# A change to a kernel

A Trainium2 kernel in raw Bass. Each change is traced through the code before it is run; then its result is given, and at the end why.

## The inputs

From the reference program:

~~~python
kernel_name = 'mk_audio_tower_d1_tok_audfeat512_r4_236433'
~~~

The reference program's inputs, by name, type and shape:

~~~text
x: float32 [16, 64, 750]
L0_tok_w1: float32 [202, 808]
L0_tok_b1: float32 [808]
L0_tok_w2: float32 [808, 128]
L0_tok_b2: float32 [128]
L0_attn_W_qkv: float32 [128, 1536]
L0_attn_W_out: float32 [512, 128]
L0_attn_b_out: float32 [128]
L0_ffn_Wr: float32 [128, 8]
L0_ffn_W1: float32 [8, 128, 512]
L0_ffn_b1: float32 [8, 512]
L0_ffn_W2: float32 [8, 512, 128]
L0_ffn_b2: float32 [8, 128]
~~~

## The kernel

This version passes the check below. Parts that the changes do not touch are left out, as marked.

~~~python
import math
from contextlib import ExitStack
import numpy as np
import concourse.bass as bass
from concourse import mybir
ds = bass.ds
class Tally:
    def __init__(self, sem):
        self.sem, self.base, self.k = sem, 0, 0
    def up(self, n=1):
        self.k += n
        return self.base + self.k
    def now(self):
        return self.base + self.k
    def enter(self, i, start, per):
        self.start, self.per, self.outer = start, per, self.base + self.k
        self.base, self.k = self.outer + (i - start) * per, 0
    def leave(self, trips):
        assert self.k == self.per, (self.k, self.per)
        self.base, self.k = self.outer + trips * self.per, 0
class Counts:
    def __init__(self, sems):
        self.t = {n: Tally(s) for n, s in sems.items()}
    def up(self, name, n=1):
        return self.t[name].up(n)
    def job(self, s):
        return s, self.t[f"slot{s}"].up()
    def enter(self, i, start, per):
        self.loop = per
        for n, k in per.items():
            self.t[n].enter(i, start, k)
    def leave(self, trips):
        for n in self.loop:
            self.t[n].leave(trips)
PLAN = [("score", 4), ("turn", 0), ("out", 1), ("turn", 1), ("relu", 2), ("score", 5), ("mix", 0),
# ... lines 36 to 41 left out
NO_JOB = ("mix", "relu", "relu next", "columns", "real imaginary", "magnitudes", "half phases",
          "every hidden")
BEFORE = ("hid", "emb", "col1", "qk", "v", "next", "relu next")
AFTER = (("out", 1), ("col2", 0), ("logit", 0))
FIRST = [("first", 0), ("first", 3), ("first", 2), ("first", 1), ("magnitudes", 2), ("emb", 0)]
START = [("columns", 3), ("half phases", 1), ("col1", 0), ("real imaginary", 3), ("qk", 0),
# ... lines 48 to 50 left out
END = [("out", 1), ("every hidden", 0), ("col2", 0), ("logit", 0)]
STEPS = [("residual", 1), ("second norm", 0), ("largest", 2), ("thresholds", 2), ("largest", 3), ("settle", 2),
         ("thresholds", 3), ("largest", 0), ("settle", 3), ("thresholds", 0),
         ("largest", 1), ("settle", 0), ("thresholds", 1), ("residual", 0), ("settle", 1), ("first norm", 0)]
STEPS_BEFORE = tuple((s, d) for s in ("largest", "thresholds", "settle") for d in (0, 1))
STEPS_AFTER = (("residual", 1), "second norm")
def steps(skip=()):
    return [(step, n) for step, n in STEPS
            if not (skip and (AFTER[0] in skip and (step in STEPS_AFTER or (step, n) in STEPS_AFTER)
                              or "next" in skip and (step, n) in STEPS_BEFORE
                              or "emb" in skip and step == "first norm"))]
# ... lines 62 to 75 left out
def per_round(rounds):
    n = {f"slot{s}": 0 for s in range(4)}
    at = 0
    for kind, k in PLAN:
        if kind not in NO_JOB:
            n[f"slot{at % 3}"] += rounds
            at += 1
        elif kind == "mix" and k % 4 == 0:
            n["slot3"] += rounds
    return n
def audio_tower(nc, x, tok_w1, tok_b1, tok_w2, tok_b2, w_qkv, w_out, b_out, w_r, e_w1, e_b1, e_w2, e_b2,
                cos_c, sin_c, out):
    f32, bf16, i32 = mybir.dt.float32, mybir.dt.bfloat16, mybir.dt.int32
    ALU, ACT, AX = mybir.AluOpType, mybir.ActivationFunctionType, mybir.AxisListType
    RMAX, RADD = bass.bass_isa.ReduceOp.max, bass.bass_isa.ReduceOp.add
    P = 128
    B, CH, T = x.shape
    PATCH = 200
    S = -(-T // PATCH)
    BINS = PATCH // 2 + 1
    HALF = PATCH // 2
    HID = tok_w1.shape[1]
    D = tok_w2.shape[1]
    MT = HID // P
    MR = HID - MT * P
    DH = 64
    HALVES = ((0, MR), (DH, DH + MR))
    ROWS = B * CH
    PARTS = ROWS * S // 1024
    NTOK = ROWS * S
    NT = NTOK // P
    G = NTOK // 512
    SEQ = NTOK // B
    HEADS = 8
    INNER = HEADS * DH
    E = w_r.shape[1]
    F = e_w1.shape[2]
    GE = E - 1
    CAP = min(1024, NTOK)
    CT = CAP // P
    EPS = 1e-5
    TINY = 1e-36
    SIGN, PI_BITS = -2147483648, 0x40490FDB
    LOWEST = -3.0e38
    rows2 = nc.dram_tensor("rows2", (NTOK, D), f32, kind="Internal").ap()
    plane = [nc.dram_tensor(f"plane{e}", (NTOK, D), f32, kind="Internal").ap() for e in range(GE)]
    ctx = ExitStack()
    with ctx:
        def sb(name, shape, dt=f32):
            return ctx.enter_context(nc.sbuf_tensor(name, shape, dt))
# ... lines 126 to 190 left out
        NS = 8
# ... lines 192 to 226 left out
        JB = 8
        BITS = 30
# ... lines 229 to 232 left out
        pr = cut([P, E, NT])
        seg32 = cut([P, E, NT])
        sel = cut([P, E, NT], bf16)
# ... lines 236 to 263 left out
        NZ = 2
        z = [cut([P, NT, D]) for i in range(NZ)]
        every_y = z[1]
        every_w = cut([P, NT])
# ... lines 268 to 288 left out
        ps = [ctx.enter_context(nc.psum_tensor(f"ps{i}", [P, 1024], f32)) for i in range(4)]
# ... lines 290 to 303 left out
        sems = {n: None if n.startswith("slot") and n[4:].isdigit() else ctx.enter_context(nc.semaphore(n))
                for n in names}
        block = ctx.enter_context(nc.Block())
        def layernorm(v, c, tiles, to, between):
# ... lines 308 to 313 left out
            v.drain()
            v.tensor_scalar(var_eps[:, :], mv[:, :, 1], EPS, None, ALU.add).then_inc(sems["ve_ok"], 1)
            between()
            v.wait_ge(sems["rstd_ok"], c.up("rstd_ok"))
# ... lines 318 to 322 left out
        def _(sp):
# ... lines 324 to 327 left out
            def part_in(i):
                sp.wait_ge(sems["fold_used"], i + 1)
                sp.dma_start(x_cur[:, :, 0:T], xr[i * (2 * P):(i + 1) * (2 * P), :].rearrange("(t p) n -> p t n", p=P))\
                    .then_inc(sems["x_in"], 16)
# ... lines 332 to 360 left out
            def rows_out(t):
                sp.wait_ge(sems["xn2_ok"], c.up("xn2_ok"))
                sp.dma_start(rows2[ds(t * 512, 512), :].rearrange("(j p) d -> p j d", p=P),
                             xn2[:, :, :]).then_inc(sems["rows_out"], 16)
# ... lines 365 to 376 left out
            def weights_in(e):
                p = e % 2
                sp.wait_ge(sems["ew_used"], e + 1)
                sp.dma_start(ew1[p][:, :], e_w1[e, :, :]).then_inc(sems[f"ew_in{p}"], 16)
                sp.dma_start(ew2[p][:, :, :], e_w2[e, :, :].rearrange("(k f) d -> f k d", f=P))\
                    .then_inc(sems[f"ew_in{p}"], 16)
                sp.dma_start(eb1[p][:, :], e_b1[e, :].rearrange("(k f) -> f k", f=P),
                             allow_slow_non_contiguous=True).then_inc(sems[f"ew_in{p}"], 16)
                sp.dma_start(eb2[p][:, :], e_b2[e, :].partition_broadcast(P)).then_inc(sems[f"ew_in{p}"], 16)
            def scattered(e):
                sp.wait_ge(sems[f"y_out{e % 2}"], (e // 2 + 1) * (16 * CT))
            for e in range(2):
                weights_in(e)
            for e in range(2, GE):
                weights_in(e)
            for e in range(GE - 2, GE):
                scattered(e)
                if e < GE - 1:
                    sp.dma_start(z[0][:, :, :], plane[e].rearrange("(p j) d -> p j d", p=P)).then_inc(sems["z_in0"], 16)
            last = plane[GE - 1].rearrange("(p j) d -> p j d", p=P)
            for q in range(4):
                rows = slice(q * NT // 4, (q + 1) * NT // 4)
# ... lines 399 to 405 left out
        def _(g):
# ... lines 407 to 424 left out
            g.engine_nop().then_inc(sems["const"], 1)
            def power():
                g.wait_ge(sems["ve_ok"], c.up("ve_ok"))
                g.tensor_tensor(rstd[:, :], var_eps[:, :], minus_half[:, :], ALU.pow)\
                    .then_inc(sems["rstd_ok"], 1)
            def anymore(d):
                g.wait_ge(sems["more_ok"], c.up("more_ok"))
                g.sem_inc(sems["pool_held"], 1)
                g.tensor_reduce(more_all[0:1, d, :], more[:, d, :], AX.C, ALU.max)\
                    .then_inc(sems["anymore_ok"], 1)
            def attention_round(skip=()):
                for step, n in steps(skip):
                    if step in ("first norm", "second norm"):
                        power()
                    elif step == "thresholds":
                        anymore(n)
            power()
            anymore(0)
            anymore(1)
            power()
            attention_round(AFTER)
            with g.Fori(0, G // 2 - 2) as r:
                c.enter(r, 0, {"ve_ok": 4, "more_ok": 8})
                for _ in range(2):
                    attention_round()
                c.leave(G // 2 - 2)
            attention_round()
            attention_round(("hid", "emb"))
            attention_round(BEFORE)
            power()
            g.wait_ge(sems["every_w_in"], 64)
            left = vb2
            for n in range(3):
                g.tensor_copy(vb2_part[n][:, :], left[:, :])
                g.drain()
                if n < 2:
                    g.tensor_tensor(vb2_left[:, :], left[:, :], vb2_part[n][:, :], ALU.subtract)
                    left = vb2_left
                    g.drain()
            g.tensor_tensor(vb2_sum[:, :], vb2_part[0][:, :], ident[0:3, 0:1].to_broadcast([3, D]), ALU.mult)
            for n in range(1, 3):
                g.tensor_tensor(vb2_part[n][:, :], vb2_part[n][:, :], ident[0:3, n:n + 1].to_broadcast([3, D]), ALU.mult)
                g.drain()
                g.tensor_tensor(vb2_sum[:, :], vb2_sum[:, :], vb2_part[n][:, :], ALU.add)
                g.drain()
            g.memset(vb2_one[:, :], 1.0)
            g.drain()
            g.engine_nop().then_inc(sems["b2_ok"], 1)
            g.wait_ge(sems["mx_in"], 1)
            g.partition_all_reduce(all_max[:, :], lg_max[:, :], P, RMAX).then_inc(sems["mx_ok"], 1)
            g.wait_ge(sems["sm_in"], 1)
            g.partition_all_reduce(all_sum[:, :], ex_sum[:, :], P, RADD).then_inc(sems["sm_ok"], 1)
            g.wait_ge(sems["ex_ok"], 1)
            g.tensor_copy(vals[:, :, :, 0], iota_r[:, 0:NT].unsqueeze(1).to_broadcast([P, E, NT]))
            g.tensor_copy(vals[:, :, :, 1], iota_p[:, :].unsqueeze(1).to_broadcast([P, E, NT]))
            g.wait_ge(sems["round_ok"], 1)
            g.tensor_tensor(rest[:, :, :], pr[:, :, :], vals[:, :, :, 2], ALU.subtract).then_inc(sems["rest_ok"], 1)
            g.wait_ge(sems["round_ok"], 2)
            g.tensor_tensor(vals[:, :, :, 4], rest[:, :, :], vals[:, :, :, 3], ALU.subtract)
            g.drain()
            g.engine_nop().then_inc(sems["vals_ok"], 1)
            g.wait_ge(sems["rows_out"], 16 * G + 1)
            def gather(e, p, half=range(CT)):
                g.wait_ge(sems["slots_ok"], e + 1)
                g.wait_ge(sems["xg_used"], e + 1)
                g.sem_inc(sems["pool_held"], 1)
                for s in half:
                    g.indirect_dma_start(xg[p][:, s, :], None, rows2[:, :],
                                         bass.IndirectOffsetOnAxis(ap=gather_at[p][:, s:s + 1], axis=0))\
                        .then_inc(sems[f"xg_in{p}"], 16)
            def scatter(e):
                p = e % 2
                g.wait_ge(sems["y_ok"], e * 2 + 1)
                g.sem_inc(sems["pool_held"], 1)
                for s in range(CT):
                    if s == CT // 2:
                        if e:
                            g.wait_ge(sems[f"y_out{1 - p}"], ((e - 1) // 2 + 1) * (16 * CT))
                            g.sem_inc(sems["y_free"], 1)
                        if 0 < e < GE - 1:
                            if e == 1:
                                g.wait_ge(sems["every_ok"], 1)
                                g.sem_inc(sems["pool_held"], 1)
                            else:
                                g.wait_ge(sems["acc"], (e - 1) * 16)
                                g.sem_inc(sems["pool_held"], 1)
                            g.dma_start(h[:, :, :].rearrange("p j d -> p (j d)"),
                                        plane[e - 1].rearrange("(p j) d -> p (j d)", p=P), accum_op=ALU.add,
                                        max_dma_last_dim=8192).then_inc(sems["acc"], 16)
                        g.wait_ge(sems["y_ok"], e * 2 + 2)
                        g.sem_inc(sems["pool_held"], 1)
                    g.indirect_dma_start(plane[e][:, :], bass.IndirectOffsetOnAxis(ap=add_at[p][:, s:s + 1], axis=0),
                                         y[p][:, s, :], None).then_inc(sems[f"y_out{p}"], 16)
            g.sem_inc(sems["y_free"], 2)
            for e in range(4):
                gather(e, e % 2)
            g.wait_ge(sems["planes_in"], 16 * (GE - 1))
            for e in range(GE - 4):
                scatter(e)
                gather(e + 4, e % 2)
            for e in range(GE - 4, GE):
                scatter(e)
            g.engine_nop().then_inc(sems["issued"], 1)
        @block.scalar
        def _(a):
            c = Counts(sems)
            a.dma_start(cosb[:, :], cos_c).then_inc(sems["basis_in"], 16)
            a.dma_start(sinb[:, :], sin_c).then_inc(sems["basis_in"], 16)
            def filled(job):
                a.wait_ge(sems[f"full{job[0]}"], job[1])
            def empty(job, dst, cols, func=ACT.Copy, **kw):
                filled(job)
                s = job[0]
                a.activation(dst, ps[s][:, 0:cols], func, **kw).then_inc(sems[f"free{s}"], 1)
            def every_gelu(i, part, job):
                filled(job)
                s = job[0]
                for q in range(2):
                    m = part * 2 + q
                    last = a.activation(vh[i % 2][:, m, :], ps[s][:, q * 512:(q + 1) * 512], ACT.Gelu,
                                        bias=vb1[:, m:m + 1])
                last.then_inc(sems[f"free{s}"], 1)
            def columns(i):
                for s, (k, dst) in enumerate(((BINS, even_t), (HALF - 1, odd_t))):
                    filled(c.job(s))
                    for t in range(2):
                        last = a.activation(
                            dst[:, t * 512:(t + 1) * 512].rearrange("k (r s) -> k s r", s=S),
                            ps[s][0:k, t * 512:(t + 1) * 512].rearrange("k (s r) -> k s r", s=S), ACT.Copy)
                    last.then_inc(sems[f"free{s}"], 1)
            def real_imaginary(i):
                if i > 1:
                    a.wait_ge(sems["ratio_ok"], i - 1)
                filled(c.job(2))
                a.activation(re[i % 2][:, :], ps[2][0:BINS, :], ACT.Copy)
                a.drain().then_inc(sems["re_ok"], 1)
                filled(c.job(3))
                a.activation(im[i % 2][:, :], ps[3][0:BINS, :], ACT.Identity, bias=zero[0:BINS, :])
                a.drain().then_inc(sems["im_ok"], 1)
                a.activation(re_sq[:, :], ps[2][0:BINS, :], ACT.Square).then_inc(sems["free2"], 1)
                a.activation(im_sq[:, :], ps[3][0:BINS, :], ACT.Square).then_inc(sems["free3"], 1)
                a.drain().then_inc(sems["sq_ok"], 1)
            def magnitudes(i):
                a.wait_ge(sems["msq_ok"], i + 1)
                a.activation(f_mag[:, i * 1024:(i + 1) * 1024], mag_sq[:, :], ACT.Sqrt).then_inc(sems["mag_ok"], 1)
            def half_phases(i):
                a.wait_ge(sems["ratio_ok"], i + 1)
                for t in (2 * i, 2 * i + 1):
                    a.activation(f_ang[:, t * 512:(t + 1) * 512], f_ang[:, t * 512:(t + 1) * 512], ACT.Arctan)\
                        .then_inc(sems["atan_ok"], 1)
            a.wait_ge(sems["zero_ok"], 1)
            columns(0)
            real_imaginary(0)
            columns(1)
            magnitudes(0)
            real_imaginary(1)
            columns(2)
            half_phases(0)
            magnitudes(1)
# ... lines 584 to 586 left out
            def attention_round(t, p, plan=PLAN, skip=()):
                for kind, n, job in walk(c, plan, skip):
                    if kind in ("first", "hid"):
                        filled(job)
                        for m in range(2 * n, min(2 * n + 2, MT)):
                            last = a.activation(hid[:, m, :], ps[job[0]][:, m % 2 * 512:(m % 2 + 1) * 512],
                                                ACT.Gelu, bias=b1c[:, m:m + 1])
                        if 2 * n == MT:
                            for r0, r1 in HALVES:
                                last = a.activation(hid_r[r0:r1, :], ps[job[0]][r0:r1, 0:256],
                                                    ACT.Gelu, bias=b1c[r0:r1, MT:MT + 1])
                        last.then_inc(sems[f"free{job[0]}"], 1)
                    elif kind == "emb":
                        filled(job)
                        a.activation(emb[:, :].rearrange("p (b n) -> p b n", b=2),
                                     ps[job[0]][:, :].rearrange("p (b n) -> p b n", b=2)[:, :, 0:2 * D], ACT.Copy)\
                            .then_inc(sems[f"free{job[0]}"], 1)
                    elif kind == "out":
                        empty(job, att[n][:, :], 2 * D)
                    elif kind == "logit":
                        filled(job)
                        a.activation(lg[:, :, ds((t - 1) * 4, 4)].rearrange("p e j -> p j e"),
                                     ps[job[0]][:, 0:4 * E].rearrange("p (j e) -> p j e", e=E), ACT.Copy)\
                            .then_inc(sems[f"free{job[0]}"], 1)
                    elif kind == "columns":
                        columns(n)
                    elif kind == "real imaginary":
                        real_imaginary(n)
                    elif kind == "magnitudes":
                        magnitudes(n)
                    elif kind == "half phases":
                        half_phases(n)
                    elif kind == "every hidden":
                        a.wait_ge(sems["every_w_in"], 64)
                        every_gelu(0, 0, job)
                    elif kind == "col1":
                        empty(job, xcur[:, :], 512)
                    elif kind == "col2":
                        empty(job, x2_all[:, ds((t - 1) * 512, 512)], 512)
                    elif kind == "qk":
                        empty(job, qk[1 - p][:, 2 * n:2 * n + 2, :].rearrange("p a n -> p (a n)"), 1024,
                              scale=DH ** -0.5 if n < 2 else 1.0)
                    elif kind == "v":
                        empty(job, v_sb[1 - p][:, 2 * n:2 * n + 2, :].rearrange("p a n -> p (a n)"), 1024)
                    elif kind in ("score", "next"):
                        empty(job, sc[n][:, :, :].rearrange("p a n -> p (a n)"), 1024)
                    elif kind in ("relu", "relu next"):
                        a.wait_ge(sems["tau_ok"], (t + 1 if kind == "relu next" else t) * 4 + (n // 2 + 1))
                        for r in range(4):
                            a.activation(prob[n % 2][:, r, :], sc[n][:, r, :], ACT.Relu,
                                         bias=minus_tau[:, n // 2, n % 2 * 4 + r:n % 2 * 4 + r + 1])
                        a.drain().then_inc(sems["relu_ok"], 1)
                    elif kind == "turn":
                        empty(job, prob_t[n % 2][:, :, :].rearrange("p a n -> p (a n)"), 1024)
                    elif kind == "mix" and n % 4 == 3:
                        empty(c.heads, o_t[:, :, :].rearrange("p a n -> p (a n)"), 1024)
            attention_round(-1, 1, FIRST)
# ... lines 644 to 654 left out
            a.wait_ge(sems["ex_in"], 1)
            a.activation(pr[:, :, :], lg[:, :, :], ACT.Exp).then_inc(sems["ex_ok"], 1)
            def halved(n, part, ok):
                a.wait_ge(sems[ok], 1)
                a.activation(half16[:, :, :], part[:, :, :], ACT.Copy)
                a.drain()
                a.activation(vals[:, :, :, 2 + n], half16[:, :, :], ACT.Copy)
                a.drain().then_inc(sems["round_ok"], 1)
            def every_out(i):
                empty(c.job(2), every_y[:, i * 4:(i + 1) * 4, :].rearrange("p j d -> p (j d)"), 512)
            halved(0, pr, "pr_ok")
            every_gelu(0, 1, c.job(3))
            every_gelu(1, 0, c.job(2))
            every_gelu(1, 1, c.job(1))
            every_out(0)
            every_gelu(2, 0, c.job(3))
            every_gelu(2, 1, c.job(1))
            halved(1, rest, "rest_ok")
            every_out(1)
            every_gelu(3, 0, c.job(3))
            every_gelu(3, 1, c.job(1))
            every_out(2)
            every_gelu(4, 0, c.job(3))
            every_gelu(4, 1, c.job(1))
            every_out(3)
            every_gelu(5, 0, c.job(3))
            every_gelu(5, 1, c.job(1))
            every_out(4)
            c.up("slot3", 1)
            every_gelu(6, 0, c.job(3))
            every_gelu(6, 1, c.job(1))
            every_out(5)
            a.drain().then_inc(sems["every_y_ok"], 1)
            c.up("slot0", BITS // 2 + 2)
            def expert_columns():
                empty(c.job(2), xg_t[:, :], 1024)
            def expert_gelus(n, p):
                a.wait_ge(sems[f"ew_in{p}"], (n + 1) * 64)
                for m in range(F // P):
                    empty(c.job(m % 2), eh[:, m, :], 1024, ACT.Gelu, bias=eb1[p][:, m:m + 1])
            expert_columns()
            expert_gelus(0, 0)
            expert_columns()
            c.up("slot3", 2)
            every_gelu(7, 0, c.job(3))
            every_gelu(7, 1, c.job(1))
            every_out(6)
            every_out(7)
            a.drain().then_inc(sems["every_y_ok"], 1)
            for e in range(1, GE):
                expert_gelus(e // 2, e % 2)
                if e + 1 < GE:
                    expert_columns()
        @block.tensor
        def _(t_):
            c = Counts(sems)
            mm = nc.tensor.matmul
            def slot(job):
                c.hidden.pop(job[0], None)
                t_.wait_ge(sems[f"free{job[0]}"], job[1])
                return ps[job[0]]
            def emptied(job):
                t_.wait_ge(sems[f"free{job[0]}"], job[1] + 1)
            def done(job, ins):
                ins.then_inc(sems[f"full{job[0]}"], 1)
            c.hidden = {}
            c.every = {}
            t_.sem_inc(sems["xg_used"], 2)
            t_.wait_ge(sems["const"], 1)
            def spectrum():
# ... lines 725 to 732 left out
                for s, basis, cols in ((2, cosb, even_t), (3, sinb, odd_t)):
# ... lines 734 to 738 left out
                    done(jobs[s], last)
            def every_hidden(i, part, job=None):
                job = job or c.job((2 if i == 1 else 3) if part == 0 else (1 if i else 3))
                c.every[i, part] = job
                o = slot(job)
                for q in range(2):
                    m = part * 2 + q
                    last = mm(o[:, q * 512:(q + 1) * 512], vw1[:, m * P:(m + 1) * P],
                              x2_all[:, i * 512:(i + 1) * 512], start=True, stop=True)
                done(job, last)
            def every_out(i, half):
                if half == 0:
                    if i == 0:
                        t_.wait_ge(sems["b2_ok"], 1)
                    for part in range(2):
                        emptied(c.every[i, part])
                    c.every_o = c.job(2)
                    slot(c.every_o)
                    mm(ps[2][:, 0:512].rearrange("p (j d) -> p j d", d=D), vb2_one[:, :],
                       vb2_sum[:, :].unsqueeze(1).to_broadcast([3, 4, D]), start=True, stop=False)
                for j in (0, 1) if half == 0 else (2, 3):
                    for k in range(F // P):
                        last = mm(ps[2][:, j * D:(j + 1) * D], vh[i % 2][:, k, j * P:(j + 1) * P], vw2[:, k, :],
                                  start=False, stop=(j == 3 and k == F // P - 1))
                if half == 1:
                    done(c.every_o, last)
# ... lines 765 to 904 left out
            def total(n, masks):
                job = c.job(0)
                o = slot(job)
                for k, mask in enumerate(masks):
                    t_.wait_ge(sems["cnt_in"], n + (k + 1))
                    rows = o[:, k * E * JB:(k + 1) * E * JB].rearrange("p (r j) -> p r j", j=JB)
                    for j in range(0, NT, JB):
                        last = mm(rows, ones[:, :], mask[:, :, j:j + JB], start=(j == 0), stop=(j + JB == NT))
                done(job, last)
# ... lines 914 to 944 left out
            def ranks(n, m):
                t_.wait_ge(sems["rk_in"], n + 1)
                job = c.job(0)
                o = slot(job)
                if m is eq:
                    rows = o[:, E * NT:E * (NT + JB)].rearrange("p (r j) -> p r j", j=JB)
                    for j in range(0, NT, JB):
                        mm(rows, ones[:, :], gt[:, :, j:j + JB], start=(j == 0), stop=(j + JB == NT))
                mm(o[:, 0:E * NT], not_before[:, :], m[:, :, :].rearrange("p e j -> p (e j)"), start=True, stop=True)
                done(job, mm(o[:, 512:512 + E * NT], ones[:, :], m[:, :, :].rearrange("p e j -> p (e j)"),
                             start=True, stop=True))
            ranks(0, eq)
            every_out(3, 1)
            ranks(1, sel)
            every_hidden(5, 0)
            every_hidden(5, 1)
            every_out(4, 0)
            def expert_slots(e, quarters=None):
                if quarters is None:
                    t_.wait_ge(sems["hot_ok"], e + 1)
                job = c.job(3)
                o = slot(job)
                for j in range(NT):
                    if quarters is not None and j % (NT // 4) == 0:
                        t_.wait_ge(sems["hot_quarter"], quarters + j // (NT // 4) + 1)
                    last = mm(o[:, 0:5 * CT], lo_hot[:, j, :], hi_val[:, j, :, :].rearrange("p v s -> p (v s)"),
                              start=(j == 0), stop=(j == NT - 1))
                done(job, last)
            def expert_columns(n, p):
                t_.wait_ge(sems[f"xg_in{p}"], (n + 1) * (16 * CT))
                job = c.job(2)
                o = slot(job)
                for s in range(CT):
                    last = nc.tensor.transpose(o[:, s * P:(s + 1) * P], xg[p][:, s, :], ident[:, :])
                done(job, last)
                return job
            def columns_used(job):
                emptied(job)
                t_.sem_inc(sems["xg_used"], 1)
            def expert_hidden(n, p, ahead=None):
                t_.wait_ge(sems[f"ew_in{p}"], (n + 1) * 64)
                jobs = []
                for m in range(F // P):
                    jobs.append(c.job(m % 2))
                    o = slot(jobs[-1])
                    for q in range(CAP // 512):
                        last = mm(o[:, q * 512:(q + 1) * 512], ew1[p][:, m * P:(m + 1) * P],
                                  xg_t[:, q * 512:(q + 1) * 512], start=True, stop=True)
                    done(jobs[-1], last)
                    if m == 1 and ahead is not None:
                        expert_slots(ahead)
                return jobs
            def expert_out(p, hidden):
                for job in hidden:
                    emptied(job)
                job = c.job(3)
                o = slot(job)
                for s in range(CT):
                    for k in range(F // P):
                        last = mm(o[:, s * D:(s + 1) * D], eh[:, k, s * P:(s + 1) * P], ew2[p][:, k, :],
                                  start=(k == 0), stop=(k == F // P - 1))
                    if s + 1 == CT // 2:
                        last.then_inc(sems["out_half"], 1)
                done(job, last)
            expert_slots(0, quarters=0)
            every_out(4, 1)
            every_hidden(6, 0)
            expert_slots(1, quarters=4)
            every_hidden(6, 1)
            every_out(5, 0)
            every_out(5, 1)
            columns_used(expert_columns(0, 0))
            hidden = expert_hidden(0, 0, 2)
            columns = expert_columns(0, 1)
            every_hidden(7, 0)
            every_hidden(7, 1)
            every_out(6, 0)
            expert_slots(3)
            every_out(6, 1)
            columns_used(columns)
            expert_out(0, hidden)
            every_out(7, 0)
            every_out(7, 1)
            for e in range(1, GE):
                hidden = expert_hidden(e // 2, e % 2)
                if e + 1 < GE:
                    columns = expert_columns((e + 1) // 2, (e + 1) % 2)
                    if e + 3 < GE:
                        expert_slots(e + 3)
                    columns_used(columns)
                expert_out(e % 2, hidden)
        @block.vector
        def _(v):
            c = Counts(sems)
            def filled(job):
                v.wait_ge(sems[f"full{job[0]}"], job[1])
                return ps[job[0]]
            def emptied(job):
                v.wait_ge(sems[f"free{job[0]}"], job[1] + 1)
            def free(job, ins):
                ins.then_inc(sems[f"free{job[0]}"], 1)
            v.sem_inc(sems["ew_used"], 2)
            v.wait_ge(sems["const"], 1)
            v.memset(x_cur[:, :, T:S * PATCH], 0.0)
# ... lines 1049 to 1052 left out
            def fold(i):
                xv = x_cur[:, :, :].rearrange("p t (s n) -> p (t s) n", n=PATCH)
                if i:
                    for s in range(2):
                        v.wait_ge(sems[f"full{s}"], i)
                v.wait_ge(sems["x_in"], (i + 1) * 16)
                v.tensor_copy(even[:, :, 0:BINS:HALF], xv[:, :, 0:BINS:HALF])
                v.tensor_tensor(even[:, :, 1:HALF], xv[:, :, 1:HALF], xv[:, :, PATCH - 1:HALF:-1], ALU.add)\
                    .then_inc(sems["fold"], 1)
                v.tensor_tensor(odd[:, :, :], xv[:, :, 1:HALF], xv[:, :, PATCH - 1:HALF:-1], ALU.subtract)\
                    .then_inc(sems["fold"], 1)
                v.drain().then_inc(sems["fold_used"], 1)
            def features(groups):
                for t in groups:
                    v.wait_ge(sems["atan_ok"], t + 1)
                    fa = f_ang[:, t * 512:(t + 1) * 512]
                    v.scalar_tensor_tensor(fa, fa, 2.0, f_cor[t // 2][:, t % 2 * 512:(t % 2 + 1) * 512],
                                           ALU.mult, ALU.add).then_inc(sems["feat_ok"], 1)
            def squares(i):
                r, m = re[i % 2], im[i % 2]
# ... lines 1073 to 1076 left out
                v.wait_ge(sems["re_ok"], i + 1)
                v.scalar_tensor_tensor(f_cor[i], r[:, :], 0.0, pi_im[:, :], ALU.is_lt, ALU.mult)
                v.wait_ge(sems["sq_ok"], i + 1)
                if i:
# ... lines 1081 to 1083 left out
            def ratios(i):
                part = slice(i * 1024, (i + 1) * 1024)
                r, m = re[i % 2], im[i % 2]
                v.wait_ge(sems["mag_ok"], i + 1)
                v.scalar_tensor_tensor(den[:, :].bitcast(i32), r[:, :].bitcast(i32), SIGN,
                                       f_mag[:, part].bitcast(i32), ALU.bitwise_and, ALU.bitwise_or)
                v.drain()
                v.tensor_tensor(den[:, :], den[:, :], r[:, :], ALU.add)
                v.drain()
                v.reciprocal(den[:, :], den[:, :])
                v.drain()
                v.tensor_tensor(f_ang[:, part], m[:, :], den[:, :], ALU.mult).then_inc(sems["ratio_ok"], 1)
            def largest(d, jobs, heads=(0, 1)):
                for u in heads:
                    emptied(jobs[u])
                v.sem_inc(sems["held"], 1)
                if 0 in heads:
                    v.drain()
                for r in range(4 * heads[0], 4 * heads[-1] + 4):
                    v.max(top[d % 2][:, r, 0:8], sc[2 * d + r // 4][:, r % 4, :])
# ... lines 1104 to 1132 left out
                v.sem_inc(sems["held"], 1)
# ... lines 1134 to 1185 left out
            def go_on():
                return v.value_load(go[0:1, 0:1], min_val=0, max_val=1) > 0
            def rest_of_refinement(d):
                newton(d)
                with v.If(go_on()):
                    newton(d)
                    with v.If(go_on()):
                        with v.Fori(0, 24):
                            with v.If(go_on()):
                                newton(d)
                            v.drain()
                        v.drain()
                v.drain()
            settled = Tally(None)
            def settle(d, more_follow):
                v.wait_ge(sems["anymore_ok"], c.up("anymore_ok"))
                v.sem_inc(sems["held"], 1)
# ... lines 1203 to 1214 left out
                nc.switch_bb(f"settled{n}")
                v.tensor_scalar(minus_tau[:, d, :], tau[:, d, :], -1.0, None, ALU.mult).then_inc(sems["tau_ok"], 1)
            def attention_round(t, skip=(), last=False):
                jobs = {(k, n): job for k, n, job in walk(c, PLAN, skip)}
                mine = steps(skip)
                closing = [n for step, n in mine if step == "settle"][-1]
                if not ahead:
                    ahead.append(v.mark_branch_hint_location())
                def pair(n):
                    kind, u = ("next", 2 * n) if n < 2 else ("score", 2 * n)
                    return [jobs[kind, u], jobs[kind, u + 1]]
                begun = None
                for (step, n), (following, after) in zip(mine, mine[1:] + [(None, None)]):
                    if step == "largest":
                        largest(n, pair(n), (1,) if n == begun else (0, 1))
                    elif step == "thresholds" and following == "largest":
                        begun = after
                        laced_thresholds(n, after, pair(after)[0])
                    elif step == "thresholds":
                        thresholds(n)
                    elif step == "settle":
                        settle(n, n != closing or not last)
                    elif step == "residual":
                        residual(jobs["out", n], t - n, n)
                    elif step == "second norm":
                        begun = 2
                        second_norm(t - 1, lambda: largest(2, pair(2), (0,)))
                    elif step == "first norm":
                        first_norm(jobs["emb", 1], t + 2)
            def residual(job, t, b):
                emptied(job)
                tiles = h[:, ds(t * 4 + 2 * b, 2), :]
                v.tensor_tensor(tiles, tiles, att[b][:, :].rearrange("p (j d) -> p j d", d=D), ALU.add)
            def first_norm(job, t):
                tiles = emb[:, :].rearrange("p (j d) -> p j d", d=D)
                emptied(job)
                v.sem_inc(sems["held"], 1)
                def kept():
                    v.tensor_tensor(h[:, ds(t * 4, 4), :], tiles, bob[:, :].unsqueeze(1).to_broadcast([P, 4, D]), ALU.add)
                layernorm(v, c, tiles, xn, kept).then_inc(sems["xn_ok"], 1)
            def second_norm(t, between):
                v.wait_ge(sems["rows_out"], t * 16 + 1)
                v.sem_inc(sems["held"], 1)
                layernorm(v, c, h[:, ds(t * 4, 4), :], xn2, between).then_inc(sems["xn2_ok"], 1)
# ... lines 1259 to 1316 left out
            v.drain()
            v.tensor_scalar(var_eps[:, :], mv[:, :, 1], EPS, None, ALU.add).then_inc(sems["ve_ok"], 1)
            v.wait_ge(sems["rows_out"], (G - 1) * 16 + 1)
            v.sem_inc(sems["held"], 1)
# ... lines 1321 to 1332 left out
            def over_tokens(m):
                return m[:, :].unsqueeze(2).to_broadcast([P, E, NT])
            def flat(m):
                return m[:, :, :].rearrange("p e j -> p (e j)")
# ... lines 1337 to 1340 left out
            v.wait_ge(sems["ex_ok"], 1)
            v.tensor_reduce(ex_sum[:, :], pr[:, :, :], AX.X, ALU.add).then_inc(sems["sm_in"], 1)
            v.wait_ge(sems["sm_ok"], 1)
            v.reciprocal(all_sum[:, :], all_sum[:, :])
            v.drain()
            v.tensor_tensor(pr[:, :, :], pr[:, :, :], over_tokens(all_sum), ALU.mult).then_inc(sems["pr_ok"], 1)
            def add_up(counts, rows):
                v.tensor_reduce(counts, ps[0][:, 0:rows * JB].rearrange("p (r j) -> p r j", j=JB), AX.X, ALU.add)\
                    .then_inc(sems["free0"], 1)
# ... lines 1350 to 1379 left out
            def ranks(mask):
                v.drain().then_inc(sems["rk_in"], 1)
                filled(c.job(0))
                if mask is eq:
                    v.tensor_reduce(above_thr[:, :], ps[0][:, E * NT:E * (NT + JB)].rearrange("p (r j) -> p r j", j=JB),
                                    AX.X, ALU.add)
                v.tensor_tensor_scan(flat(rank), flat(seg32), ps[0][:, 512:512 + E * NT], 0.0, ALU.mult, ALU.add)
                v.drain()
                if mask is eq:
                    v.tensor_scalar(wanted[:, :], above_thr[:, :], -1.0, float(CAP), ALU.mult, ALU.add)
                v.tensor_tensor(flat(rank), flat(rank), ps[0][:, 0:E * NT], ALU.add).then_inc(sems["free0"], 1)
                v.drain()
# ... lines 1392 to 1407 left out
            v.sem_inc(sems["held"], 1)
            def compared(j0, j1):
                for j in range(j0, j1):
                    v.tensor_scalar(lo_hot[:, j, :], iota_b[:, :], lo_e[:, j:j + 1], None, ALU.is_equal)
            def one_hots(e, first=False, quarters=False):
                v.tensor_copy(lo_e[:, :], lo_f[:, ds(e, 1), :].rearrange("p e j -> p (e j)"))
                v.drain()
                hi = hi_f[:, ds(e, 1), :].rearrange("p e j -> p (e j)")
                va = vals[:, ds(e, 1), :, :].rearrange("p e j n -> p (e j) n")
                if not first and not quarters:
                    compared(0, NT)
                v.tensor_tensor(hi_hot[:, :, :], iota_r[:, 1:CT + 1].unsqueeze(1).to_broadcast([P, NT, CT]),
                                hi.unsqueeze(2).to_broadcast([P, NT, CT]), ALU.is_equal)
                v.drain()
                v.tensor_tensor(hi_val[:, :, :, :], hi_hot[:, :, :].unsqueeze(2).to_broadcast([P, NT, 5, CT]),
                                va.unsqueeze(3).to_broadcast([P, NT, 5, CT]), ALU.mult)
                for q in range(4 if quarters else 0):
                    compared(q * NT // 4, (q + 1) * NT // 4)
                    v.drain().then_inc(sems["hot_quarter"], 1)
                for q in range(4 if first else 0):
                    rows = slice(q * NT // 4, (q + 1) * NT // 4)
                    v.tensor_tensor(lo_hot[:, rows, :], iota_b[:, :].unsqueeze(1).to_broadcast([P, NT // 4, P]),
                                    lo_e[:, rows].unsqueeze(2).to_broadcast([P, NT // 4, P]), ALU.is_equal)
                    v.drain().then_inc(sems["hot_quarter"], 1)
                v.drain().then_inc(sems["hot_ok"], 1)
            def slots(n, p, first=False):
                e = n * 2 + p
                job = c.job(3)
                free(job, v.tensor_copy(parts[:, :, :].rearrange("p v s -> p (v s)"), filled(job)[:, 0:5 * CT]))
                v.drain()
                if not first:
                    v.wait_ge(sems[f"xg_in{p}"], n * (16 * CT))
                v.scalar_tensor_tensor(gather_at[p][:, :], parts[:, 0, :], float(P), parts[:, 1, :], ALU.mult, ALU.add)
                v.drain().then_inc(sems["slots_ok"], 1)
                v.tensor_tensor(parts[:, 2, :], parts[:, 2, :], parts[:, 3, :], ALU.add)
                v.scalar_tensor_tensor(slot_i[:, ds(e, 1), :].rearrange("p e s -> p (e s)"), parts[:, 1, :], float(NT),
                                       parts[:, 0, :], ALU.mult, ALU.add)
                v.drain()
                v.tensor_tensor(slot_w[:, ds(e, 1), :].rearrange("p e s -> p (e s)"), parts[:, 2, :], parts[:, 4, :],
                                ALU.add)
                v.drain()
            def weighted(n, p):
                e = n * 2 + p
                v.wait_ge(sems[f"ew_in{p}"], (n + 1) * 64)
                v.wait_ge(sems["y_free"], e + 1)
                job = c.job(3)
                v.tensor_copy(add_at[p][:, :], slot_i[:, ds(e, 1), :].rearrange("p e s -> p (e s)"))
                w = slot_w[:, ds(e, 1), :].rearrange("p e s -> p (e s)")
                v.wait_ge(sems[f"ew_in{p}"], (n + 1) * 64)
                for half in range(2):
                    if half == 0:
                        v.wait_ge(sems["out_half"], e + 1)
                        v.sem_inc(sems["held"], 1)
                    else:
                        filled(job)
                        v.sem_inc(sems["held"], 1)
                    s0, s1 = half * CT // 2, (half + 1) * CT // 2
                    o3 = ps[3][:, s0 * D:s1 * D].rearrange("p (s d) -> p s d", d=D)
                    v.tensor_tensor(o3, o3, eb2[p][:, :].unsqueeze(1).to_broadcast([P, CT // 2, D]), ALU.add)
                    v.drain()
                    weigh = v.tensor_tensor(y[p][:, s0:s1, :], o3,
                                            w[:, s0:s1].unsqueeze(2).to_broadcast([P, CT // 2, D]), ALU.mult)
                    if half == 1:
                        free(job, weigh)
                        v.sem_inc(sems["ew_used"], 1)
                    v.drain().then_inc(sems["y_ok"], 1)
            def every_added(groups):
                for j in range(groups.start * 4, groups.stop * 4):
                    v.scalar_tensor_tensor(h[:, j, :], every_y[:, j, :], every_w[:, j:j + 1], h[:, j, :],
                                           ALU.mult, ALU.add)
            c.up("slot3", 5)
            one_hots(0, first=True)
            slots(0, 0, first=True)
            c.up("slot3", 1)
            one_hots(1, quarters=True)
            slots(0, 1, first=True)
            one_hots(2)
            slots(1, 0)
            c.up("slot3", 1)
            one_hots(3)
            slots(1, 1)
            v.tensor_tensor(every_w[:, :], pr[:, E - 1, :], sel[:, E - 1, :], ALU.mult)
            v.wait_ge(sems["every_y_ok"], 1)
            v.drain()
            every_added(range(0, 6))
            weighted(0, 0)
            v.wait_ge(sems["every_y_ok"], 2)
            v.sem_inc(sems["held"], 1)
            every_added(range(6, 8))
            v.drain().then_inc(sems["every_ok"], 1)
            for e in range(4, GE):
                one_hots(e)
                slots(e // 2, e % 2)
                weighted((e - 3) // 2, (e - 3) % 2)
            for e in range(GE - 3, GE):
                weighted(e // 2, e % 2)
            v.wait_ge(sems["issued"], 1)
            v.sem_inc(sems["held"], 1)
            v.wait_ge(sems["acc"], 16 * (GE - 2))
            v.sem_inc(sems["held"], 1)
            v.wait_ge(sems["z_in0"], 16)
            v.sem_inc(sems["held"], 1)
            v.tensor_tensor(h[:, :, :], h[:, :, :], z[0][:, :, :], ALU.add).then_inc(sems["z_used"], 1)
            v.drain()
            for q in range(4):
                rows = slice(q * NT // 4, (q + 1) * NT // 4)
                v.wait_ge(sems[f"zq_in{q}"], 16)
                v.sem_inc(sems["held"], 1)
                v.tensor_tensor(h[:, rows, :], h[:, rows, :], z[1][:, rows, :], ALU.add)\
                    .then_inc(sems["z_used"], 1)
_INS = ['x', 'L0_tok_w1', 'L0_tok_b1', 'L0_tok_w2', 'L0_tok_b2', 'L0_attn_W_qkv', 'L0_attn_W_out', 'L0_attn_b_out',
        'L0_ffn_Wr', 'L0_ffn_W1', 'L0_ffn_b1', 'L0_ffn_W2', 'L0_ffn_b2']
_OUT = ((16, 256, 128), 'float32')
def spectrum_bases(patch=200):
    k, n = np.arange(patch // 2 + 1), np.arange(patch // 2 + 1)
    angle = 2.0 * np.pi * ((n[:, None] * k[None, :]) % patch) / patch
    cosines, sines = np.cos(angle), -np.sin(angle)
    sines[:, 0] = 0.0
    sines[:, -1] = 0.0
    return cosines.astype(np.float32), sines[1:-1].astype(np.float32)
def build(nc, shapes):
    args = [nc.dram_tensor(f"in_{n}_dram", shape, dt, kind="ExternalInput").ap() for n, shape, dt in shapes]
    cosines, sines = spectrum_bases()
    cos_c = nc.dram_tensor("cosines", cosines.shape, mybir.dt.float32, kind="ExternalInput").ap()
    sin_c = nc.dram_tensor("sines", sines.shape, mybir.dt.float32, kind="ExternalInput").ap()
    out = nc.dram_tensor("out_0_dram", _OUT[0], mybir.dt.float32, kind="ExternalOutput").ap()
    audio_tower(nc, *args, cos_c, sin_c, out)
# ... lines 1535 to 1550 left out
~~~

## The check

Each version is built for the chip and then run in the instruction-level simulator with its race detector on. The run must end, and the outputs must be finite and agree with the reference within bounds. A version can fail by a data race, a semaphore race, a deadlock, NaN or inf, wrong values, a read of memory that it has not written, or a refusal by the build. The simulator fills memory that was never written with NaN and refuses most reads of bytes that still belong to an earlier tile.

## Change 1, to the kernel above

~~~diff
--- before.py
+++ after.py
@@ -451,7 +451,6 @@
             attention_round()
             attention_round(("hid", "emb"))
             attention_round(BEFORE)
-            power()
             g.wait_ge(sems["every_w_in"], 64)
             left = vb2
             for n in range(3):
@@ -470,6 +469,7 @@
             g.memset(vb2_one[:, :], 1.0)
             g.drain()
             g.engine_nop().then_inc(sems["b2_ok"], 1)
+            power()
             g.wait_ge(sems["mx_in"], 1)
             g.partition_all_reduce(all_max[:, :], lg_max[:, :], P, RMAX).then_inc(sems["mx_ok"], 1)
             g.wait_ge(sems["sm_in"], 1)
@@ -492,6 +492,7 @@
                     g.indirect_dma_start(xg[p][:, s, :], None, rows2[:, :],
                                          bass.IndirectOffsetOnAxis(ap=gather_at[p][:, s:s + 1], axis=0))\
                         .then_inc(sems[f"xg_in{p}"], 16)
+                    g.drain()
             def scatter(e):
                 p = e % 2
                 g.wait_ge(sems["y_ok"], e * 2 + 1)
@@ -515,6 +516,7 @@
                         g.sem_inc(sems["pool_held"], 1)
                     g.indirect_dma_start(plane[e][:, :], bass.IndirectOffsetOnAxis(ap=add_at[p][:, s:s + 1], axis=0),
                                          y[p][:, s, :], None).then_inc(sems[f"y_out{p}"], 16)
+                    g.drain()
             g.sem_inc(sems["y_free"], 2)
             for e in range(4):
                 gather(e, e % 2)
@@ -677,6 +679,7 @@
             every_gelu(4, 0, c.job(3))
             every_gelu(4, 1, c.job(1))
             every_out(3)
+            a.drain().then_inc(sems["every_y_ok"], 1)
             every_gelu(5, 0, c.job(3))
             every_gelu(5, 1, c.job(1))
             every_out(4)
@@ -981,7 +984,7 @@
             def columns_used(job):
                 emptied(job)
                 t_.sem_inc(sems["xg_used"], 1)
-            def expert_hidden(n, p, ahead=None):
+            def expert_hidden(n, p, ahead=None, behind=1):
                 t_.wait_ge(sems[f"ew_in{p}"], (n + 1) * 64)
                 jobs = []
                 for m in range(F // P):
@@ -991,7 +994,7 @@
                         last = mm(o[:, q * 512:(q + 1) * 512], ew1[p][:, m * P:(m + 1) * P],
                                   xg_t[:, q * 512:(q + 1) * 512], start=True, stop=True)
                     done(jobs[-1], last)
-                    if m == 1 and ahead is not None:
+                    if m == behind and ahead is not None:
                         expert_slots(ahead)
                 return jobs
             def expert_out(p, hidden):
@@ -1014,7 +1017,7 @@
             every_out(5, 0)
             every_out(5, 1)
             columns_used(expert_columns(0, 0))
-            hidden = expert_hidden(0, 0, 2)
+            hidden = expert_hidden(0, 0, 2, behind=0)
             columns = expert_columns(0, 1)
             every_hidden(7, 0)
             every_hidden(7, 1)
@@ -1026,12 +1029,9 @@
             every_out(7, 0)
             every_out(7, 1)
             for e in range(1, GE):
-                hidden = expert_hidden(e // 2, e % 2)
+                hidden = expert_hidden(e // 2, e % 2, e + 3 if e + 3 < GE else None)
                 if e + 1 < GE:
-                    columns = expert_columns((e + 1) // 2, (e + 1) % 2)
-                    if e + 3 < GE:
-                        expert_slots(e + 3)
-                    columns_used(columns)
+                    columns_used(expert_columns((e + 1) // 2, (e + 1) % 2))
                 expert_out(e % 2, hidden)
         @block.vector
         def _(v):
@@ -1481,24 +1481,27 @@
             c.up("slot3", 1)
             one_hots(1, quarters=True)
             slots(0, 1, first=True)
+            v.tensor_tensor(every_w[:, :], pr[:, E - 1, :], sel[:, E - 1, :], ALU.mult)
             one_hots(2)
+            v.wait_ge(sems["every_y_ok"], 1)
+            v.sem_inc(sems["held"], 1)
+            every_added(range(0, 4))
             slots(1, 0)
             c.up("slot3", 1)
             one_hots(3)
-            slots(1, 1)
-            v.tensor_tensor(every_w[:, :], pr[:, E - 1, :], sel[:, E - 1, :], ALU.mult)
-            v.wait_ge(sems["every_y_ok"], 1)
-            v.drain()
-            every_added(range(0, 6))
-            weighted(0, 0)
             v.wait_ge(sems["every_y_ok"], 2)
             v.sem_inc(sems["held"], 1)
-            every_added(range(6, 8))
-            v.drain().then_inc(sems["every_ok"], 1)
+            every_added(range(4, 6))
+            slots(1, 1)
             for e in range(4, GE):
                 one_hots(e)
+                weighted((e - 4) // 2, (e - 4) % 2)
                 slots(e // 2, e % 2)
-                weighted((e - 3) // 2, (e - 3) % 2)
+                if e == 4:
+                    v.wait_ge(sems["every_y_ok"], 3)
+                    v.sem_inc(sems["held"], 1)
+                    every_added(range(6, 8))
+                    v.drain().then_inc(sems["every_ok"], 1)
             for e in range(GE - 3, GE):
                 weighted(e // 2, e % 2)
             v.wait_ge(sems["issued"], 1)
~~~

### Trace

1. The diff, hunk by hunk.
 - Pool: the last `power()` moves from before the `every_w_in` wait to after the `b2_ok` increment. It touches `ve_ok`, `rstd_ok`, `rstd`, `var_eps`, and the `vb2_*` buffers by timing.
 - Pool: `g.drain()` after each indirect DMA in `gather` and in `scatter`.
 - Scalar: one more `every_y_ok` increment, after `every_out(3)`.
 - Tensor: `expert_hidden` gains `behind`. `expert_slots(2)` moves to after m = 0, and in the last loop `expert_slots(e + 3)` moves into `expert_hidden` after m = 1. This touches PSUM slot 3 and `hot_ok`.
 - Vector: `every_w` is written earlier, `every_added` is split into groups 0-3, 4-5 and 6-7, `weighted(0, 0)` is taken out, and the loop calls `weighted` with `e - 4` before `slots`. This touches `y_ok`, `ew_used`, `y_free`, `out_half`, `full3`/`free3`, `every_ok`.

2. Does the moved `power()` close a cycle? Pool's b2 work waits only on `every_w_in` 64, which the scalar engine also waits for in its "every hidden" branch. Vector's final norm increments `ve_ok` and then waits on `rows_out` with no need of `b2_ok` in the printed lines. PE waits for `b2_ok` in `every_out(0, 0)`. Pool still takes `ve_ok` with the same tally and reaches `mx_in` after it. No cycle shows. The `vb2_*` writes may now precede vector's `ve_ok`; whether those buffers share bytes with attention buffers depends on `cut`/`carve`, which are partly left out, so nothing is claimed.

3. Do the Pool drains block? A drain waits for the engine to go idle; the DMAs it follows wait on no semaphore themselves. The Trainium skill says DMA engines do not wait on semaphores, so a drain there cannot wait for a later instruction. Only time is spent.

4. Do the three `every_y_ok` values cover their reads? Scalar increments after `every_out(3)`, after `every_out(5)` and after `every_out(7)`, each behind `a.drain()`. Vector waits 1 for `range(0, 4)` (j 0-15), 2 for `range(4, 6)` (j 16-23) and 3 for `range(6, 8)` (j 24-31). `every_out(i)` writes `i * 4:(i + 1) * 4`, so each group is complete. All increments come from one engine in order.
 `every_w` is written before `one_hots(2)`, whose `v.drain()` instructions separate it from `every_added`. Its operands `pr` and `sel` existed before this section. Whether `every_w` overlies another buffer again depends on `cut`.

5. Do the earlier waits for `every_y_ok` close a cycle? Value 1 needs PE's `every_out(3, 1)`, issued after `ranks(0, eq)`, before any expert slot. Value 2 needs `every_out(5, 1)`, which PE issues after `expert_slots(1, quarters=4)`; that needs `one_hots(1)` only, done earlier on vector. Value 3 needs `every_out(7, 1)`, which PE issues after `expert_out(0, hidden)`. That `expert_out` needs slot 3 freed by `slots(1, 1)`, and vector runs it before the wait for 3. These close.

6. Slot 3 order on PE, from `expert_slots(0)`: S0, hidden(6,0), S1, S2, hidden(7,0), S3, O0, then loop e = 1: S4, O1; e = 2: S5, O2; and so on, where S is `expert_slots` and O is `expert_out`. The last S is S(GE-1), in trip e = GE-4, followed by O(GE-4), O(GE-3), O(GE-2), O(GE-1).
 Vector's order now: slots 0, skip, slots 1, slots 2, skip, slots 3, then trip e = 4: `one_hots(4)`, weighted 0, slots 4. It matches O0, S4. Trip e = 5: weighted 1, slots 5, matching O1, S5. `one_hots(5)` overwrites `lo_hot` only after slots 4 took its filled bank, so S4 has read it.

7. First trips on the other counts. Weighted 0 needs `y_free` 1 (initial 2) and `out_half` 1 from O0. Pool's `scatter(0)` takes `y_ok` 1 and 2, then `gather(4, 0)` takes `slots_ok` 5 from slots 4 and `xg_used` 5 = 2 + columns 0, 1, 2. `scatter(1)` takes `y_ok` 3, then `every_ok`, which vector posts in trip e = 4 after slots 4. Weighted 2 needs `y_free` 3, posted in `scatter(1)`. These run.

8. The last trip: does the loop still cover every expert? Before, `weighted(0, 0)` plus `(e - 3)` for e = 4..GE-1 gave experts 0..GE-4, and the tail `for e in range(GE - 3, GE)` gave the remaining three. Now the loop gives `(e - 4)`, that is experts 0..GE-5, and the tail, unchanged, starts at GE-3. Expert GE-4 is called nowhere. With GE = 7 as an illustration: e = 4, 5, 6 give 0, 1, 2; the tail gives 4, 5, 6; expert 3 is missing.

9. Following that to an outcome with general GE. After slots(GE-1) vector enters weighted(GE-3). Its `ew_in` wait can be met: `ew_used` stands at 2 + (GE-4) = GE-2, and `weights_in(GE - 3)` asks for GE-2. Next is `v.wait_ge(sems["y_free"], e + 1)`, so GE-2.
 `y_free` is 2 from the start plus one for each of scatters 1..GE-5 that passed its middle: 2 + (GE-5) = GE-3. The next increment is inside `scatter(GE-4)`, which begins with `g.wait_ge(sems["y_ok"], e * 2 + 1)` = 2(GE-4)+1. Weighted 0..GE-5 posted two each: 2(GE-4). One is missing, and only vector posts `y_ok`.
 So vector waits for Pool and Pool waits for vector. For GE = 7: `y_free` 4 against 5, `y_ok` 6 against 7.

10. Could another engine release it? Only Pool posts `y_free`. PE finishes O(GE-4), then O(GE-3) waits on `free3`, which vector's missing `weighted` would have posted, so PE stops as well. Even without the `y_free` wait, `out_half` would stand at GE-3 against GE-2. For GE = 4 the loop is empty and expert 0 is missing: weighted 1 passes `y_free` 2 but waits `out_half` 2 while O1 waits on `free3`. The same stall follows.

11. Weighing. The skipped expert GE-4 stalls vector, Pool and PE on every schedule, and no output pass can complete. A race from the earlier `vb2_*` or `every_w` writes is only possible and rests on unseen layout. Wrong values cannot be reached because the run does not end. The forecast is a deadlock near the end of the expert loop.

Verdict before the run: it deadlocks (chance of passing: 2 in 100).

### Result

The version deadlocked.

~~~text
DeadlockException: Deadlock detected!
simulate(): machine quiescent with 41 timeline(s) still parked — deadlock:
  Core 0: DVE waits for PL, PL waits for DVE.
  The program has branches, so an instruction said to be still to come may never run.
  Core 0: DVE is stuck at I-12749 (TensorCopy
~~~

## Trying a fix

Steps 8 to 10 found it: no `weighted` call covers expert GE-4. The message parks DVE on PL and PL on DVE, matching `y_free` against `y_ok`. It is cut at "DVE is stuck at I-12749 (TensorCopy", likely the `add_at` copy after that wait. The tail must start one expert earlier.

~~~diff
--- before.py
+++ after.py
@@ -1503,5 +1503,5 @@
                     every_added(range(6, 8))
                     v.drain().then_inc(sems["every_ok"], 1)
-            for e in range(GE - 3, GE):
+            for e in range(GE - 4, GE):
                 weighted(e // 2, e % 2)
             v.wait_ge(sems["issued"], 1)
~~~

The loop covers experts 0 to GE-5 and the tail now covers GE-4 to GE-1, so vector's slot 3 jobs again match the tensor engine's order: slots GE-1, then the last four outputs. `y_ok` reaches 2*GE and each `y_free` wait has its scatter. The remaining risk is a race that the deadlock hid. That keeps the chance moderate. Chance of passing: 74 in 100.

The patched version passed the check.

The run confirms that the wider tail ends the deadlock, with no race or wrong value reported; it was not run on a chip. This is a cure: `range(GE - 4, GE)` weights the skipped expert, adds no wait beyond those inside that missing call and gives up no part of the change. No other printed loop shows the same slip.

## Why change 1 failed

The rule is the code's own counting: `weighted` is the only poster of `y_ok`, two for each expert, and `scatter(e)` waits for totals that assume each earlier expert was weighted. Before the change, the call `weighted(0, 0)` together with the loop's `(e - 3)` reached GE-4, so a tail from GE-3 left no gap. A chip running these waits would hang too (not run).

The trace in hindsight. Step 8 decided it, by listing the experts that loop and tail cover; the counts of step 9 recount correctly.

Step 5 is false in one phrase: `expert_slots(1, quarters=4)` "needs `one_hots(1)` only". It also calls `slot(job)`, which waits on `free3`, posted by the scalar engine's `every_gelu(6, 0, ...)`. That wait closes no cycle, so the finding stands.

Steps 2 and 4 left buffer layout open because `cut` and `carve` are partly left out. The patched version keeps the moved `power()` and the early `every_w` write, and its run reported no race there. Step 11 called such a race only possible.

To carry over. When a software-pipelined loop's lag is changed, as from `e - 3` to `e - 4`, and a prologue call is removed, list the indices that prologue, loop and tail cover together. A skipped index leaves its semaphore counts short for every engine that waits on them.
